# A change to a kernel

A Trainium2 kernel in raw Bass. Each change is traced through the code before it is run; then its result is given, and at the end why.

## The inputs

From the reference program:

~~~python
kernel_name = 'mk_conv_seq_d2_conv_nhwc256_87b617'
~~~

The reference program's inputs, by name, type and shape:

~~~text
x: float32 [4, 64, 64, 256]
L0_conv_norm_g: float32 [256]
L0_conv_norm_b: float32 [256]
L0_conv_in_proj_W: float32 [256, 768]
L0_conv_fwd_xproj_W: float32 [384, 64]
L0_conv_fwd_dt_W: float32 [48, 384]
L0_conv_fwd_dt_b: float32 [384]
L0_conv_fwd_A_log: float32 [384, 8]
L0_conv_fwd_D: float32 [384]
L0_conv_bwd_xproj_W: float32 [384, 64]
L0_conv_bwd_dt_W: float32 [48, 384]
L0_conv_bwd_dt_b: float32 [384]
L0_conv_bwd_A_log: float32 [384, 8]
L0_conv_bwd_D: float32 [384]
L0_conv_dw_kernel: float32 [3, 3, 1, 384]
L0_conv_pw_W: float32 [384, 384]
L0_conv_gate: float32 [384]
L0_conv_out_W: float32 [384, 256]
L0_conv_norm2_g: float32 [256]
L0_conv_norm2_b: float32 [256]
L0_conv_fuse_W1: float32 [256, 512]
L0_conv_fuse_b1: float32 [512]
L0_conv_fuse_W2: float32 [512, 256]
L0_conv_fuse_b2: float32 [256]
L1_conv_Wf: float32 [256, 32]
L1_conv_bf: float32 [32]
L1_conv_Wg: float32 [256, 32]
L1_conv_bg: float32 [32]
L1_conv_Wh: float32 [256, 256]
L1_conv_bh: float32 [256]
L1_conv_Wo: float32 [256, 256]
L1_conv_bo: float32 [256]
L1_conv_gamma: float32 [1]
~~~

## The kernel

This version passes the check below. Parts that the changes do not touch are left out, as marked.

~~~python
from contextlib import ExitStack
import concourse.bass as bass
from concourse import mybir
ALU = mybir.AluOpType
ACT = mybir.ActivationFunctionType
AX = mybir.AxisListType
F32 = mybir.dt.float32
F32R = mybir.dt.float32r
P = 128
B, H, W, C = 4, 64, 64, 256
INNER = 384
STATES = 8
RANK = 48
CK = C // 8
EPS = 1e-5
KB = C // P
CB = INNER // P
TOK = 512
TILES = B * H * W // TOK
PER_IMAGE = H * W // TOK
ROWS = TOK // W
T = 4
SPLIT = 3 * CK
# ... lines 24 to 46 left out
CHAINS = 2 * STATES
# ... lines 48 to 50 left out
QUARTERS = 4
# ... lines 52 to 62 left out
FRONT_BANKS, BACK_BANKS, STATE_BANKS = 3, 2, 3
# ... lines 64 to 80 left out
TILE_LIST = [op for q in range(CHAINS) for op in slot_ops(q)]
TILE_OPS = len(TILE_LIST)
# ... lines 83 to 96 left out
def front_job(tile, step):
    it = iteration_of(tile, step)
    return jobs_before(it) + jobs_of(it).index(step) + 1
def front_bank(tile, step):
    return BANK_OF[step]
def begun_in(it):
    if exact(it) and it == -1:
        return jobs(True, (1,), True)
    return jobs(True, (0,) if exact(it) and it == TILES - 1 else (0, 1), True)
def bank_user_before(tile, step):
    it = iteration_of(tile, step)
    begun = begun_in(it)
    same = [s for s in begun[:begun.index(step)] if BANK_OF[s] == BANK_OF[step]]
# ... lines 110 to 113 left out
    before = begun_in(it - 1) if exact(it) else begun_in(it)
# ... lines 115 to 121 left out
    same = [s for s in BACK_JOBS if s.startswith(BY_DVE) == dve]
    return dve, len(same) * g + same.index(step) + 1
def state_op(k, q, op):
    return TILE_OPS * k + TILE_LIST.index((q, op)) + 1
def chain_done(k, q, op):
    return state_op(k, q, op) if q >= 0 else state_op(k - 1, q + CHAINS, op)
def multiplied(f, d, t):
# ... lines 129 to 134 stand in the diff
        def sb(name, shape, dt=F32):
            return ctx.enter_context(nc.sbuf_tensor(name, shape, dt))
        def sem(name):
# ... lines 138 to 153 stand in the diff
        at = iter(range(n_cols))
        g1_c, b1_c, g2_c, b2_c = ([next(at) for _ in range(KB)] for _ in range(4))
        df_c, db_c, gate_c = ([next(at) for _ in range(CB)] for _ in range(3))
        fb1_c = [next(at) for _ in range(4)]
        bh_c = [next(at) for _ in range(KB)]
        mix = sb("mix", [P, 4, CB])
        diag = sb("mix_diag", [P, 2, CB, P])
        fg_bias = sb("fg_bias", [P, 1])
        in_bias = sb("in_bias", [P, 2 * CB])
        proj_bias = sb("proj_bias", [P, 1])
# ... lines 164 to 170 stand in the diff
        two = sb("two", [64 + RANK, P], F32R)
# ... lines 172 to 191 stand in the diff
        y_tok = sb("y_tok", [P, 2, T, INNER])
        y_ch = sb("y_ch", [P, CB, TOK])
        conv_sb = y_ch
        x_ch = y_ch
        xb = sb("xb", [P, T, C])
# ... lines 197 to 200 left out
        xt = sb("xt", [P, KB, TOK])
        hid = sb("hid", [P, 2 * KB, TOK])
        h2 = hid[:, 0:2, :].rearrange("p i (t c) -> p (i t) c", t=2)
        v_st = hid[:, :, :].bitcast(F32R).rearrange("p (i t) c -> p i t c", i=2)
        fg_hi = sb("fg_hi", [P, TOK], F32R)
        fg_lo = sb("fg_lo", [P, TOK], F32R)
        psF = [ctx.enter_context(nc.psum_tensor(f"psF{i}", [P, 512], F32)) for i in range(FRONT_BANKS)]
        psB = [ctx.enter_context(nc.psum_tensor(f"psB{i}", [P, 512], F32)) for i in range(BACK_BANKS)]
        psS = [ctx.enter_context(nc.psum_tensor(f"psS{i}", [P, 512], F32)) for i in range(STATE_BANKS)]
# ... lines 210 to 214 left out
        bias_raw = dt[0:66, 0, 0, 0:3, :].rearrange("p t c -> p (t c)")[:, 0:2 * INNER + C]
        x_tok = x.rearrange("b (j wr dr) (wc dc) c -> (b j) dr dc wr wc c", wr=ROWS // 2, dr=2, dc=2)
        x_row = x.rearrange("b h w c -> (b h) w c")
        def load_front(sp, f):
            for t in range(T):
                sp.dma_start(xf[:, t, :], x_tok[f, t // 2, t % 2]).then_inc(x_loaded, 16)
            above = 0 if f == 0 else ROWS * f - 1
            below = B * H - 1 if f == TILES - 1 else ROWS * f + ROWS
            sp.dma_start(xf[0:W, T, :], x_row[above]).then_inc(x_loaded, 16)
            sp.dma_start(xf[W:P, T, :], x_row[below]).then_inc(x_loaded, 16)
# ... lines 225 to 228 left out
        def state(q):
            return psS[q % STATE_BANKS if q < CHAINS - 1 else 1][:, 0:INNER]
# ... lines 231 to 233 left out
        front_full = sem("front_full")
        front_out = sem("front_out")
        rates_ok = sem("rates_ok")
        u_mul = sem("u_mul")
        arg_ok = sem("arg_ok")
        acc_ok = sem("acc_ok")
# ... lines 240 to 242 left out
        state_ok = sem("state_ok")
# ... lines 244 to 246 left out
        back_act = sem("back_act")
        fg_high = sem("fg_high")
        v_high = sem("v_high")
        fg_stored = sem("fg_stored")
        v_stored = sem("v_stored")
# ... lines 252 to 257 stand in the diff
                if at in here:
                    yield step, k + at, at
        def iterations(body):
            body(-1, 1, "front")
            body(0, 0, "noback")
            for k in range(1, TILES - 1):
                body(k, k % 2, "all")
            body(TILES - 1, 1, "tail")
            body(TILES, 0, "back")
        block = ctx.enter_context(nc.Block())
# ... lines 268 to 278 stand in the diff
                    sp.wait_ge(back_dve, emptied(g, "fg0")[1])
                    for dst, r0, parts in ((f_d, 0, (fg_hi, fg_hi, fg_lo)), (g_d, CK, (fg_hi, fg_lo, fg_hi))):
                        for i, src in enumerate(parts):
                            sp.dma_start(dst[g, i * CK:(i + 1) * CK, :],
                                         src[r0:r0 + CK, :].bitcast(F32)).then_inc(fg_stored, 16)
                    if not exact(g) or g < TILES - 1:
# ... lines 285 to 287 left out
                    for i in range(2):
                        sp.wait_ge(back_dve, emptied(g, f"v{i}")[1])
                        sp.dma_start(v_d[g, :, 2 * i:2 * i + 2, :], v_st[:, i, :, :].bitcast(F32)).then_inc(v_stored, 16)
            iterations(body)
            sp.wait_ge(res_stored, 16 * TILES)
            sp.wait_ge(fg_stored, 96 * TILES)
            sp.wait_ge(v_stored, 32 * TILES)
        @block.tensor
        def _(pe):
            def turn(out, in_):
                return pe.transpose(out, in_, ident[:, :])
            def front(step, f, par):
# ... lines 300 to 304 left out
                bank = psF[front_bank(f, job)]
                n, user, user_tile = bank_user_before(f, job)
                if n is not None and not (kind == "conv" and step[-1] in "bc"):
                    pe.wait_ge(front_out, n)
# ... lines 309 to 316 left out
                elif kind in ("inx", "z", "proj"):
# ... lines 318 to 321 left out
                    else:
                        outs = bank[:, :].rearrange("p (h n) -> p h n", h=2)
                        src = xnt[:, :, :, 0:TOK // 2]
                        c0 = INNER + int(i or 0) * P
                        wts = xproj_w if kind == "proj" else in_w[:, :, c0:c0 + P]
                    if job in ("proj", "inx0"):
                        pe.wait_ge(front_out, front_job(f, "xnth"))
                    for kb in range(KB):
                        mm = pe.matmul(outs, wts[:, kb, :], src[:, kb], start=kb == 0, stop=kb == KB - 1)
                elif kind == "bct":
                    pe.wait_ge(front_out, front_job(f, "proj"))
                    for t in range(T):
                        mm = turn(bank[:, t * P:(t + 1) * P], proj_sb[:, t * P:(t + 1) * P])
                elif kind == "conv":
                    if step.endswith("a"):
                        pe.sem_inc(conv_begun, 1)
                    if step == "conv0a":
                        pe.wait_ge(front_out, front_job(f, "inx5"))
                        pe.sem_inc(conv_begun, 1)
# ... lines 341 to 353 left out
                    if dy == 2:
                        mm.then_inc(front_full, CB)
                    return
                elif kind == "pw":
                    if i == "0":
                        pe.wait_ge(front_out, front_job(f, "conv2"))
# ... lines 360 to 362 left out
                elif step.startswith("dt"):
                    t = int(step[3])
                    if step == "dtf0":
                        pe.wait_ge(front_out, front_job(f, "proj"))
# ... lines 367 to 379 left out
                    mm.then_inc(front_full, 2)
                    return
                elif kind == "xk":
                    pe.wait_ge(front_out, front_job(f, f"inx{2 * int(i) + 1}"))
                    for t in range(T):
                        mm = turn(bank[:, t * P:(t + 1) * P], x_ch[:, int(i), t * P:(t + 1) * P])
                mm.then_inc(front_full, 1)
            def back(step, g, par):
# ... lines 388 to 397 left out
                if kind == "yt":
                    pe.wait_ge(front_out, front_job(g, f"pw{i}"))
# ... lines 400 to 403 left out
                    if i == 0:
                        pe.wait_ge(state_ok, TILE_OPS * (g + 1))
                        pe.wait_ge(acc_ok, CHAINS * (g + 1))
# ... lines 407 to 428 left out
                elif kind == "w2":
                    if i == 0:
                        pe.wait_ge(back_act, emptied(g, "w13")[1])
                    for t in range(2):
                        for fb in range(2 * KB):
                            t4 = 2 * i + t
                            pe.matmul(bank[:, t * C:(t + 1) * C], hid[:, fb, t4 * P:(t4 + 1) * P],
                                      w2[:, fb, :], start=fb == 0, stop=False)
                        mm = pe.matmul(bank[:, t * C:(t + 1) * C], two[:, :], b2_row, start=False, stop=True)
# ... lines 438 to 442 left out
                elif kind == "fg":
                    if i == 0:
                        pe.wait_ge(back_act, emptied(g, "x1t1")[1])
                    for kb in range(KB):
                        mm = pe.matmul(bank[0:2 * CK, :], fg_w[:, kb, :], xt[:, kb, :],
                                       start=kb == 0, stop=kb == KB - 1)
                elif kind == "v":
                    for t in range(2):
                        for kb in range(KB):
                            t4 = 2 * i + t
# ... lines 453 to 460 stand in the diff
                        front(step, tile, 1 - par if at == 1 else par)
            iterations(body)
        @block.scalar
        def _(act):
            def front(step, f, par):
# ... lines 466 to 469 left out
                if step == "ln1_norm":
                    act.wait_ge(stats1_ok, 4 * f + 4)
                    for i in range(T + 1):
                        last = nc.scalar.activation(xf[:, i, :], xf[:, i, :], ACT.Identity, scale=std1[:, i, :],
# ... lines 474 to 477 left out
                bank = psF[front_bank(f, job)]
                act.wait_ge(front_full, front_job(f, job))
                if job in ("xnt0", "xnt1"):
                    last = nc.scalar.activation(xnt[:, int(job[-1]), :, 0:TOK // 2],
                                                bank[:, :].rearrange("p (h n) -> p h n", h=2), ACT.Copy)
                elif job == "xnth":
                    last = nc.scalar.activation(xnt[:, :, :, TOK // 2:], bank[:, 0:KB * P].rearrange(
# ... lines 485 to 499 left out
                elif job == "bct":
                    if not (exact(f) and f < 2):
                        act.wait_ge(state_ok, TILE_OPS * (f - 1))
# ... lines 503 to 510 left out
                elif job.startswith("dt"):
                    d, t = "fb".index(job[2]), int(job[3])
                    if t == 0 and f > 1:
                        act.wait_ge(u_mul, multiplied(f - 2, d, T - 1))
                        act.wait_ge(arg_ok, CHAINS * (f - 2) + STATES * (d + 1))
# ... lines 516 to 533 left out
                last.then_inc(front_out, 1)
            def back(step, g, par):
# ... lines 536 to 539 left out
                if step == "ln2_norm":
                    act.wait_ge(stats2_ok, 4 * g + 4)
                    if not (exact(g) and g == 0):
                        act.wait_ge(v_stored, 32 * g)
# ... lines 544 to 559 left out
                elif step == "fg0":
                    if not (exact(g) and g == 0):
                        act.wait_ge(fg_stored, 96 * g)
                    nc.scalar.activation(fg_hi[0:2 * CK, :], bank[0:2 * CK, :], ACT.Identity,
                                         bias=fg_bias[0:2 * CK, :]).then_inc(fg_high, 1)
# ... lines 565 to 567 left out
            def turn_rates():
                for d, raw in enumerate((y_tok, u)):
                    act.wait_ge(rates_loaded, 32)
                    src = raw[:, :, :, :].rearrange("p a t c -> p (a t c)").rearrange("p (c n) -> p n c", n=STATES)
                    nc.scalar.activation(rates[:, d, :, :], src, ACT.Exp).then_inc(rates_ok, 1)
            def decays(k, q):
                act.wait_ge(arg_ok, CHAINS * k + q + 1)
                if not (exact(k) and k == 0 and q < STATE_BANKS):
                    act.wait_ge(state_ok, chain_done(k, STATE_BANK_BEFORE.get(q, q - STATE_BANKS), "z3"))
# ... lines 577 to 601 left out
        def _(pool):
            def multiply(f, step, par):
                d, t = "fb".index(step[2]), int(step[3])
                pool.wait_ge(front_out, front_job(f, "dtf3" if d == 0 else "dtb3"))
                if t == 0 and d == 0:
                    pool.wait_ge(front_out, front_job(f, "xk2"))
                if t == 0 and not (exact(f) and f == 0):
                    pool.wait_ge(state_ok, TILE_OPS * f if d == 1 else state_op(f - 1, STATES - 1, "z3"))
                nc.gpsimd.tensor_tensor(u[:, d, t, :], dt[:, par, d, t, :], x_win[:, t, :], ALU.mult).then_inc(u_mul, 1)
            def exponents(k, q, par):
                d, n = q // STATES, q % STATES
                pool.wait_ge(front_out, front_job(k, f"dt{'fb'[d]}3"))
                if not (exact(k) and k == 0 and q < RING):
                    pool.wait_ge(acc_ok, CHAINS * k + q - RING + 1)
                for j in range(1, T):
                    last = nc.gpsimd.tensor_tensor(dec[:, q % RING, j - 1, :], dt[:, par, d, token_of(d, j), :],
                                                   rates[:, d, n, :], ALU.mult)
                last.then_inc(arg_ok, 1)
            def last_step(k, q, par):
                d = q // STATES
# ... lines 622 to 624 left out
                if q == STATES:
                    pool.wait_ge(state_ok, TILE_OPS * k + TILE_LIST.index((1, "e1")) + 1)
                if not (exact(k) and k == 0 and q == 0):
                    pool.wait_ge(acc_ok, CHAINS * k + q)
                pool.wait_ge(state_ok, state_op(k, q, "z3"))
                nc.gpsimd.tensor_tensor(y_tok[:, par, t, :], y_tok[:, par, t, :], dec[:, q % RING, T - 2, :],
                                        ALU.add).then_inc(acc_ok, 1)
            def body(k, par, part):
                for step, tile, at in steps(POOL_ORDER, k, part):
                    if step.startswith("um"):
                        multiply(tile, step, (1 - par) if at else par)
                    elif step.startswith("arg"):
                        exponents(tile, int(step[3:]), (1 - par) if at else par)
                    elif step.startswith("acc"):
# ... lines 639 to 644 stand in the diff
                base = 4 * tile
                if what == "stats":
                    for i in range(n):
                        last = nc.vector.bn_stats(stats[:, i, :], x_in[:, i, :])
                elif what == "mean":
# ... lines 650 to 652 left out
                    dve.sem_inc(apart, 1)
# ... lines 654 to 663 left out
            def front(step, f, par):
                if step.startswith("ln1") and step != "ln1_std":
                    if step == "ln1_stats":
                        dve.wait_ge(x_loaded, 96 * (f + 1))
                    norm_step(step[4:], f, xf, T + 1, stats1, mv1, std1, shift1, stats1_ok, std1_ok, norm1_ok)
                elif step == "gd_mul":
                    dve.wait_ge(front_out, front_job(f, "bct"))
                    nc.vector.tensor_tensor(bcm[:, par, :, :, :], bc[:, par, 0:T:T - 1, :, 0:STATES],
                                            bc[:, par, 0:T:T - 1, :, STATES:2 * STATES], ALU.mult).then_inc(direct_ok, 1)
# ... lines 673 to 676 left out
            def back(step, g, par):
# ... lines 678 to 692 left out
                if step.startswith("v"):
                    dve.wait_ge(v_high, 2 * g + i + 1)
                    nc.vector.tensor_tensor(v_st[:, i, :, C:2 * C], bank[:, :].rearrange("p (t c) -> p t c", t=2),
                                            v_st[:, i, :, 0:C].bitcast(F32), ALU.subtract).then_inc(back_dve, 1)
                    return
                dve.wait_ge(back_full, back_job(g, step))
                if step.startswith("yt"):
                    dve.wait_ge(front_out, front_job(g, f"z{i}"))
# ... lines 701 to 707 left out
            def states(k, par, slot, j):
# ... lines 709 to 711 left out
                def done(q, op):
                    dve.wait_ge(state_ok, state_op(k, q, op))
# ... lines 714 to 718 left out
                def own_term(at):
# ... lines 720 to 723 left out
                    if at == 0:
                        dve.wait_ge(acc_ok, CHAINS * k + STATES)
                    nc.vector.scalar_tensor_tensor(y_tok[:, par, t, :], u[:, d, t, :], coef, y_tok[:, par, t, :],
                                                   ALU.mult, ALU.add).then_inc(state_ok, 1)
                for q, op in part_of_slot(slot, j):
# ... lines 729 to 734 left out
                    if op == "p1":
# ... lines 736 to 741 left out
                        dve.wait_ge(exp_ok, 2 * (CHAINS * k + q) + 1)
                        t0 = token_of(d, 0)
                        nc.vector.scalar_tensor_tensor(s_t, u[:, d, t0, :], scalar(q, t0, "b"), s_t,
                                                       ALU.mult, ALU.mult).then_inc(state_ok, 1)
                    elif kind == "z":
                        done(q, "y2")
                        nc.vector.scalar_tensor_tensor(dec[:, q % RING, T - 2, :], s_t, scalar(q, t, "c"),
                                                       dec[:, q % RING, T - 2, :], ALU.mult,
                                                       ALU.mult).then_inc(state_ok, 1)
                    elif kind == "p":
                        done(q, "y1")
                        dve.wait_ge(exp_ok, 2 * (CHAINS * k + q) + 2)
                        nc.vector.tensor_tensor(s_t, s_t, dec[:, q % RING, step - 1, :],
                                                ALU.mult).then_inc(state_ok, 1)
                    elif kind == "s":
                        done(q, f"p{step}")
                        nc.vector.scalar_tensor_tensor(s_t, u[:, d, t, :], scalar(q, t, "b"), s_t,
                                                       ALU.mult, ALU.add).then_inc(state_ok, 1)
                    else:
                        y_t = y_tok[:, par, t, :]
                        done(q, f"s{step}")
                        if q == 0:
                            nc.vector.tensor_scalar(y_t, s_t, scalar(q, t, "c"), None, ALU.mult).then_inc(state_ok, 1)
                        else:
                            y_before(q, step)
                            nc.vector.scalar_tensor_tensor(y_t, s_t, scalar(q, t, "c"), y_t,
                                                           ALU.mult, ALU.add).then_inc(state_ok, 1)
            def finish_weights():
                parts = [(bias_row[r0:r0 + 2, 0:n], bias_raw[r0:r0 + 2, 0:n], r0)
                         for r0, n in ((0, 2 * INNER + C), (64, 2 * INNER))]
# ... lines 772 to 787 left out
                for cb in range(CB):
                    for tap in range(9):
                        last = nc.vector.tensor_scalar(conv_w[:, cb, tap, :], eye[:, :], taps[:, cb, tap:tap + 1], None,
                                                       ALU.mult)
                for kind in range(2):
                    for cb in range(CB):
# ... lines 794 to 801 stand in the diff
                        back(step, tile, 1 - par)
                    else:
                        front(step, tile, 1 - par if at == 1 else par)
                    if tile == 0 and step == "ln1_shift":
                        finish_weights()
            iterations(body)
FIRST_LOADS, FIRST_VECTORS = 5, 6
def prepare(nc, w, m):
    ctx = ExitStack()
    with ctx:
        def sem(name):
            return ctx.enter_context(nc.semaphore(name))
        wh, wo, wh_t = (m["hid"][:, i, :].rearrange("p (b c) -> p b c", b=KB) for i in range(3))
        bh_rep = m["hid"][:, 3, 0:KB * P].rearrange("p (b c) -> p b c", b=KB)
        bo_bc = m["hid"][:, 3, KB * P:KB * P + C]
        in_raw = m["gel"][:, :, :].rearrange("p cb n -> p (cb n)").rearrange("p (kb n) -> p kb n", kb=KB)
        in_g = m["q_sb"][:, :, :].rearrange("p cb n -> p (cb n)").rearrange("p (kb n) -> p kb n", kb=KB)
        in_gt = m["x_win"][:, 0:CB, 0:KB * P]
        xproj_raw = m["xt"][:, 0, 0:CB * P].rearrange("p (cb n) -> p cb n", cb=CB)
# ... lines 821 to 824 left out
        ps, psB, psD = m["psF"], m["psB"], m["psS"]
# ... lines 826 to 849 left out
        for cb in range(CB):
            for i in range(QUARTERS):
                o0, c0 = CK * ((i + cb) % QUARTERS), cb * P + CK * i
# ... lines 853 to 867 left out
        with nc.Block() as block:
# ... lines 869 to 885 left out
            def _(pool):
# ... lines 887 to 902 left out
                nc.gpsimd.memset(m["edge"][:, 2 * PER_IMAGE - 1:2 * TILES:2 * PER_IMAGE], 0.0).then_inc(built, 1)
# ... lines 904 to 947 left out
            def _(dve):
# ... lines 949 to 955 left out
                nc.vector.tensor_copy(m["in_w"][:, :, :], in_g)
# ... lines 957 to 963 left out
                nc.vector.tensor_copy(m["in_bias"][:, :], psB[0][:, 0:2 * CB]).then_inc(split_done_dve, 1)
# ... lines 965 to 973 left out
                nc.vector.tensor_copy(m["xproj_w"][:, :, :], xproj_ps)
                nc.vector.tensor_reduce(m["eye"][:, :], ident[:, :].rearrange("p (i c) -> p c i", i=QUARTERS), AX.X,
# ... lines 976 to 979 left out
                nc.vector.tensor_tensor(mix[:, 3, :], col[:, f0:f0 + CB], col[:, b0:b0 + CB], ALU.add).then_inc(dve_ok, 1)
                dve.wait_ge(dve_ok, 2)
                nc.vector.tensor_tensor(mix[:, 2, :], mix[:, 3, :], mix[:, 0, :], ALU.mult).then_inc(split_done_dve, 1)
                nc.vector.tensor_tensor(m["mixed_bias"][:, :], m["in_bias"][:, 0:CB], mix[:, 0, :], ALU.mult)
# ... lines 984 to 986 left out
                nc.vector.tensor_tensor(bo_bc, bo_bc, ps[2][:, 0:C], ALU.add).then_inc(dve_ok, 1)
# ... lines 988 to 991 left out
KEYS = PER_IMAGE * T
QT = TOK // P
MAX_STEPS = 26
MAX_AT = {}
for _r in range(KEYS):
# ... lines 997 to 1003 stand in the diff
def layer1(nc, keep, f_d, g_d, v_d, xres_d, out):
    ctx = ExitStack()
    with ctx:
        def sb(name, shape, dt=F32):
            return ctx.enter_context(nc.sbuf_tensor(name, shape, dt))
        def ps(name):
            return ctx.enter_context(nc.psum_tensor(name, [P, 512], F32))
# ... lines 1011 to 1025 stand in the diff
        o_ch = sb("o_ch", [P, KB, TOK])
        total = sb("total", [P, QT])
        ps_o = [ps(f"ps_o{i}") for i in range(KB)]
        ps_s = [ps(f"ps_s{i}") for i in range(2)]
# ... lines 1030 to 1040 stand in the diff
        max_ok = sem("max_ok")
        bcast_ok = sem("bcast_ok")
        s_full = sem("s_full")
        ph_ok = sem("ph_ok")
        probs_ok = sem("probs_ok")
        pl_ok = sem("pl_ok")
        acc_ok = sem("acc_ok")
# ... lines 1048 to 1058 left out
        def chunks(eng, body):
            def pair(img, h, at=("mid", "mid")):
                for par in range(2):
                    body(PER_IMAGE * img + 2 * h + par, par, img, PER_IMAGE // 2 * img + h, at[par])
            final = PER_IMAGE // 2 - 1
            pair(0, 0, ("first", "mid"))
# ... lines 1065 to 1069 left out
                    pair(img, h)
                pair(img, final, ("before", "turn"))
            with eng.Fori(0, final) as h:
                pair(B - 1, h)
            pair(B - 1, final, ("late", "last"))
# ... lines 1075 to 1085 stand in the diff
                    n = KEYS * c + m
                    pool.wait_ge(probs_ok, n + 1 + AHEAD)
                    pool.wait_ge(lo_done[1], n + 1)
                    nc.gpsimd.tensor_tensor(pl[:, m % DEPTH, :], probs[:, m % DEPTH, :],
                                            ph[:, m % DEPTH, :].bitcast(F32), ALU.subtract).then_inc(pl_ok, 1)
                    if m in RES_AT:
                        qt = RES_AT.index(m)
                        pool.wait_ge(res_loaded[par], 16 * (half + 1))
                        nc.gpsimd.tensor_tensor(res[:, par, qt, :], res[:, par, qt, :], keep["res_bc"][:, :],
# ... lines 1095 to 1097 left out
        def _(sp):
            def load_keys_max(img):
                sp.dma_start(f_max[0:SPLIT, :, :].bitcast(F32),
                             f_d[bass.ds(img * PER_IMAGE, PER_IMAGE)].rearrange("j r n -> r j n")
                             ).then_inc(fmax_loaded, 16)
            def load_keys_values(img, j):
                sp.dma_start(f_st[0:SPLIT, j, :].bitcast(F32), f_d[img * PER_IMAGE + j]).then_inc(kv_loaded[j], 16)
                for part, dst in ((slice(0, C), vh[:, T * j:T * j + T, :]), (slice(C, 2 * C), vl[:, T * j:T * j + T, :])):
                    sp.dma_start(dst.bitcast(F32), v_d[img * PER_IMAGE + j, :, :, part]).then_inc(kv_loaded[j], 16)
            def load_queries(c, par):
                sp.dma_start(gq[par][0:SPLIT, :].bitcast(F32), g_d[c]).then_inc(g_loaded[par], 16)
            def load_res(c, par):
                sp.dma_start(res[:, par, :, :], xres_d[c]).then_inc(res_loaded[par], 16)
# ... lines 1111 to 1122 stand in the diff
                    sp.wait_ge(turn_out, QT * c + QT)
                    store(c - 1, 1 - par)
                    sp.wait_ge(out_stored, 16 * T * c)
                if at != "last":
                    load_res(c + 1, 1 - par)
                if at == "before":
                    sp.wait_ge(max_full, KEYS * (c + 2))
                    load_keys_max(img + 1)
                for j in range(PER_IMAGE - 1 if at == "turn" else 0):
                    sp.wait_ge(lo_done[1], KEYS * c + T * j + T + DEPTH)
                    load_keys_values(img + 1, j)
                if at not in ("late", "last"):
                    sp.wait_ge(s_full, KEYS * c + KEYS)
                    load_queries(c + 2, par)
                if at == "turn":
                    sp.wait_ge(lo_done[1], KEYS * (c + 1) + DEPTH)
                    load_keys_values(img + 1, PER_IMAGE - 1)
            chunks(sp, body)
            c = B * PER_IMAGE - 1
            sp.wait_ge(turn_out, QT * c + 2 * QT)
            store(c, 1)
            sp.wait_ge(out_stored, 16 * T * (c + 1))
        @block.tensor
        def _(pe):
# ... lines 1147 to 1156 stand in the diff
                          start=True, stop=True).then_inc(max_full, 1)
            def spread_max(c):
                pe.wait_ge(max_ok, 4 * c + 3)
                for qt in range(QT):
                    mm = pe.transpose(ps_m[0][:, qt * P:(qt + 1) * P], shift_hl[:, qt, :], ident[:, :])
                mm.then_inc(bcast_ok, 1)
            def scores(c, par, img, m):
                if m == 0:
                    pe.wait_ge(max_ok, 4 * c + 4)
                if m % T == 0:
                    pe.wait_ge(kv_loaded[m // T], 48 * (img + 1))
                pe.wait_ge(probs_ok, KEYS * c + m - 2 + 1 + AHEAD)
                pe.matmul(ps_s[m % 2][:, :], f_st[:, m // T, m % T * P:(m % T + 1) * P], gq[par][:, :],
                          start=True, stop=True).then_inc(s_full, 1)
            def values_high(c, m, cb):
                if cb == 0:
                    pe.wait_ge(ph_ok, KEYS * c + m + 1)
                if m == 0:
                    pe.wait_ge(o_out[cb], c + 1)
                for v in (vh, vl):
                    mm = pe.matmul(ps_o[cb][:, :], v[:, m, cb * P:(cb + 1) * P], ph[:, m % DEPTH, :],
                                   start=m == 0 and v is vh, stop=False)
                if cb == KB - 1:
                    mm.then_inc(hi_done, 1)
            def values_low(c, m, cb):
                if cb == 0:
                    pe.wait_ge(pl_ok, KEYS * c + m + 1 + DEPTH)
                pe.matmul(ps_o[cb][:, :], vh[:, m, cb * P:(cb + 1) * P], pl[:, m % DEPTH, :],
                          start=False, stop=m == KEYS - 1).then_inc(lo_done[cb], 1)
            def sum_keys(c):
                pe.wait_ge(sums_out, c + 2)
                pe.wait_ge(turn_out, QT * c + QT)
# ... lines 1189 to 1191 left out
            def turn_half(c, half):
# ... lines 1193 to 1196 left out
                else:
                    pe.wait_ge(turn_out, QT * c + QT // 2 + QT)
                for i in range(QT // 2):
                    qt = QT // 2 * half + i
# ... lines 1201 to 1209 left out
            def body(c, par, img, half, at):
                for m in range(KEYS):
                    ending = m == KEYS - 1
                    if m > 0:
                        values_high(c, m, 0)
                    if at != "first":
                        finish(c - 1, m)
                    if m + AHEAD < KEYS:
                        scores(c, par, img, m + AHEAD)
                    elif at != "last":
                        scores(c + 1, 1 - par, img + 1 if at == "turn" else img, m + AHEAD - KEYS)
                    if at != "last":
                        for r in MAX_AT.get(m, []):
                            scores_max(c + 1, 1 - par, half + par, r, img + 1 if at == "turn" else None)
                        if m == MAX_SPREAD:
                            spread_max(c + 1)
                    if m == 0:
                        values_high(c, m, 0)
                    if not ending:
                        values_high(c, m, 1)
                    for cb in range(KB):
                        if ending and cb == 1:
                            values_high(c, m, 1)
                        if m > 0:
                            values_low(c, m - 1, cb)
                        if ending:
                            values_low(c, m, cb)
            pe.sem_inc(hi_done, DEPTH)
# ... lines 1238 to 1247 stand in the diff
            for m in range(TURN_AT[-1] + 1):
                finish(B * PER_IMAGE - 1, m)
        @block.scalar
        def _(act):
            act.sem_inc(probs_ok, AHEAD)
            act.sem_inc(o_out[0], 1)
            act.sem_inc(sums_out, 1)
            def take_o(c):
                act.wait_ge(lo_done[0], KEYS * c + KEYS + DEPTH)
                act.wait_ge(turn_full, 2 * c + 2)
                nc.scalar.activation(o_ch[:, 0, :], ps_o[0][:, :], ACT.Copy).then_inc(o_out[0], 1)
            def take_sums(c):
                act.wait_ge(acc_ok, KEYS * c + KEYS + DEPTH)
# ... lines 1261 to 1263 left out
            def body(c, par, img, half, at):
                for m in range(KEYS):
                    n = KEYS * c + m
                    if m == 1 and at != "first":
                        take_o(c - 1)
                    if m == AHEAD and at != "first":
# ... lines 1270 to 1274 left out
                    act.wait_ge(acc_ok, n + 1)
# ... lines 1276 to 1280 left out
        def _(dve):
            def reduce_max(c, r):
                dve.wait_ge(max_full, KEYS * c + r + 1)
                qt, kc = r // PER_IMAGE, r % PER_IMAGE
                nc.vector.tensor_reduce(part_max[:, qt, kc:kc + 1], ps_m[r % 2][:, :], AX.X, ALU.max).then_inc(max_out, 1)
            def shift_parts(c):
                row, hi, lo = ps_t[:, 0:QT], shift_hl[:, :, 96], shift_hl[:, :, 97]
                dve.wait_ge(max_out, KEYS * (c + 1) + 2)
                if not (exact(c) and c == 0):
                    dve.wait_ge(turn_out, QT * (c - 1) + QT)
                    dve.wait_ge(bcast_ok, c)
                nc.vector.tensor_reduce(row, part_max[:, :, :], AX.X, ALU.max, negate=True).then_inc(max_ok, 1)
# ... lines 1293 to 1296 left out
            def shift_rows(c, par):
                dve.wait_ge(bcast_ok, c + 1)
                nc.vector.tensor_copy(gq[par][96:P, :], ps_m[0][96:P, :]).then_inc(max_ok, 1)
            def add_keys(c, m):
                n = KEYS * c + m
                dve.wait_ge(probs_ok, n + 1 + AHEAD)
                if m == 0:
                    dve.wait_ge(sums_out, c + 1)
                    nc.vector.tensor_copy(ps_a[:, :], probs[:, m % DEPTH, :]).then_inc(acc_ok, 1)
                else:
                    dve.wait_ge(acc_ok, n + DEPTH)
                    nc.vector.tensor_tensor(ps_a[:, :], probs[:, m % DEPTH, :], ps_a[:, :], ALU.add).then_inc(acc_ok, 1)
            def take_o(c):
                dve.wait_ge(lo_done[1], KEYS * c + KEYS + DEPTH)
                dve.wait_ge(turn_full, 2 * c + 2)
                nc.vector.tensor_copy(o_ch[:, 1, :], ps_o[1][:, :]).then_inc(o_out[1], 1)
            def invert(c):
                dve.wait_ge(sum_full, c + 1)
                if not (exact(c) and c == 0):
                    dve.wait_ge(turn_out, QT * c + QT)
# ... lines 1317 to 1319 left out
                nc.vector.reciprocal(ps_t[:, 0:QT], total[:, :]).then_inc(total_ok, 1)
                dve.wait_ge(total_ok, 3 * c + 2)
                nc.vector.tensor_scalar(total[:, :], ps_t[:, 0:QT], gamma_sb[:, 0:1], None, ALU.mult).then_inc(total_ok, 1)
            def write_out(c, par, half):
                dve.wait_ge(turn_full, 2 * c + half + 1 + 2)
                if half == 0:
                    dve.wait_ge(total_ok, 3 * c + 3)
                    dve.wait_ge(res_ok, QT * c + QT)
                for i in range(QT // 2):
                    qt = QT // 2 * half + i
                    nc.vector.scalar_tensor_tensor(res[:, par, qt, :], ps_t[:, i * C:(i + 1) * C], total[:, qt:qt + 1],
                                                   res[:, par, qt, :], ALU.mult, ALU.add).then_inc(turn_out, 1)
# ... lines 1332 to 1336 left out
            def body(c, par, img, half, at):
                if at != "first":
                    take_o(c - 1)
                for m in range(KEYS):
                    if at != "last":
                        for r in MAX_AT.get(m, []):
                            reduce_max(c + 1, r)
                    add_keys(c, m)
                    if at != "first":
                        finish(c - 1, m, 1 - par)
                    if at != "last":
                        if m == MAX_REDUCE:
# ... lines 1349 to 1360 stand in the diff
            chunks(dve, body)
            take_o(B * PER_IMAGE - 1)
            for m in range(TURN_AT[-1] + 1):
                finish(B * PER_IMAGE - 1, m, 1)
def exact_zero(v):
    return isinstance(v, int) and v == 0
def build(nc, x, w, out):
    f_d = nc.dram_tensor("keys_d", [TILES, SPLIT, TOK], F32, kind="Internal").ap()
    g_d = nc.dram_tensor("queries_d", [TILES, SPLIT, TOK], F32, kind="Internal").ap()
    v_d = nc.dram_tensor("values_d", [TILES, P, T, 2 * C], F32, kind="Internal").ap()
    xres_d = nc.dram_tensor("residual_d", [TILES, P, T, C], F32, kind="Internal").ap()
    with ExitStack() as ctx:
        keep = {
            "ident": ctx.enter_context(nc.sbuf_tensor("ident", [P, P], F32)),
# ... lines 1375 to 1381 stand in the diff
       'bwd_dt_W', 'bwd_dt_b', 'bwd_A_log', 'bwd_D', 'dw_kernel', 'pw_W', 'gate', 'out_W', 'norm2_g', 'norm2_b',
       'fuse_W1', 'fuse_b1', 'fuse_W2', 'fuse_b2']
_L1 = ['Wf', 'bf', 'Wg', 'bg', 'Wh', 'bh', 'Wo', 'bo', 'gamma']
def kernel(**inputs):
# ... lines 1386 to 1392 left out
    for short, name in names.items():
        a = _np.ascontiguousarray(inputs[name])
        arrays[f"in_{name}_dram"] = a
        args[short] = nc.dram_tensor(f"in_{name}_dram", a.shape, _mybir.dt.from_np(a.dtype), kind="ExternalInput").ap()
    out = nc.dram_tensor("out_0_dram", (B, H, W, C), F32, kind="ExternalOutput").ap()
# ... lines 1398 to 1400 left out
~~~

## The check

Each version is built for the chip and then run in the instruction-level simulator with its race detector on. The run must end, and the outputs must be finite and agree with the reference within bounds. A version can fail by a data race, a semaphore race, a deadlock, NaN or inf, wrong values, a read of memory that it has not written, or a refusal by the build. The simulator fills memory that was never written with NaN and refuses most reads of bytes that still belong to an earlier tile.

## Change 1, to the kernel above

~~~diff
--- before.py
+++ after.py
@@ -129,6 +129,15 @@
     return 2 * T * f + T * d + t + 1
 def token_of(d, j):
     return j if d == 0 else T - 1 - j
+def spread_out(counts):
+    first, here = 0, {}
+    for step, n in counts:
+        here[step] = range(first, first + n)
+        first += n
+    assert first == PER_IMAGE * T
+    return here
+EARLY_PE = spread_out([("h2t0", 8), ("w10", 4), ("w11", 4), ("w12", 4), ("w13", 4), ("w20", 8)])
+EARLY_DVE = spread_out([("ln2_rstd", 4), ("w20", 28)])
 def layer0(nc, keep, x, w, f_d, g_d, v_d, xres_d):
     ctx = ExitStack()
     with ctx:
@@ -138,16 +147,18 @@
             return ctx.enter_context(nc.semaphore(name))
         gamma_sb = keep["gamma"]
         ident, ones = keep["ident"], keep["ones"]
-        in_w = sb("in_w", [P, KB, 2 * INNER])
-        xproj_w = sb("xproj_w", [P, KB, P])
-        dt_w = sb("dt_w", [P, INNER])
-        pw_w = sb("pw_w", [P, CB, INNER])
+        def over(name, other, words, shape):
+            return nc.alloc_sbuf_tensor_at(name, [P] + shape, F32, offset=keep["place"][other] + 4 * words)
+        in_w = over("in_w", "keys_max", 0, [KB, 2 * INNER])
+        xproj_w = over("xproj_w", "values_high", 7680, [KB, P])
+        dt_w = over("dt_w", "values_low", 6144, [INNER])
+        pw_w = over("pw_w", "values_low", 7040, [CB, INNER])
         out_w = sb("out_w", [P, CB, C])
         w1 = sb("w1", [P, KB, 2 * C])
         w2 = sb("w2", [P, 2 * KB, C])
         fg_w = sb("fg_w", [P, KB, 2 * CK])
         value_w = sb("value_w", [P, KB, C])
-        conv_w = sb("conv_w", [P, CB, 9, CK])
+        conv_w = over("conv_w", "keys", 3072, [CB, 9, CK])
         eye = sb("eye", [P, CK])
         n_cols = 4 * KB + 3 * CB + 4 + KB
         col = sb("col", [P, n_cols])
@@ -164,7 +175,7 @@
         mixed_bias = sb("mixed_bias", [P, CB])
         halo_bias = sb("halo_bias", [P, CB, 2 * TILES])
         eps = sb("eps", [P, 1])
-        rates = sb("rates", [P, 2, STATES, INNER])
+        rates = over("rates", "values_high", 0, [2, STATES, INNER])
         bias_row = sb("bias_row", [64 + RANK, 2 * INNER + C], F32R)
         dtb_row = bias_row[:, 0:2 * INNER].rearrange("p (d c) -> p d c", d=2)
         b2_row = bias_row[:, 2 * INNER:]
@@ -172,20 +183,20 @@
         taps = sb("taps", [P, CB, 9])
         edge = sb("edge", [P, 2 * TILES])
         res_bc = keep["res_bc"]
-        xf = sb("xf", [P, T + 1, C])
+        xf = over("xf", "keys_max", 2816, [T + 1, C])
         stats1 = sb("stats1", [P, T + 1, 6])
         mv1 = sb("mv1", [P, T + 1, 2])
         std1 = sb("std1", [P, T + 1, 1])
         shift1 = sb("shift1", [P, T + 1, 1])
-        xnt = sb("xnt", [P, KB, 2, TOK // 2 + W])
+        xnt = over("xnt", "keys_max", 1536, [KB, 2, TOK // 2 + W])
         xp = sb("xp", [P, 2, CB, ROWS + 2, W + 2])
-        proj_sb = sb("proj_sb", [P, TOK])
-        bc = sb("bc", [P, 2, T, 2, 2 * STATES])
+        proj_sb = over("proj_sb", "values_low", 6528, [TOK])
+        bc = over("bc", "values_high", 7936, [2, T, 2, 2 * STATES])
         bcm = sb("bcm", [P, 2, 2, 2, STATES])
         direct = sb("direct", [P, 2, 2, 2, 1])
-        dt = sb("dt", [P, 2, 2, T, INNER])
-        x_win = sb("x_win", [P, T, INNER])
-        u = sb("u", [P, 2, T, INNER])
+        dt = over("dt", "values_low", 0, [2, 2, T, INNER])
+        x_win = over("x_win", "values_high", 6144, [T, INNER])
+        u = over("u", "keys", 0, [2, T, INNER])
         q_sb = sb("q_sb", [P, CB, TOK])
         gel = sb("gel", [P, CB, TOK])
         dec = sb("dec", [P, RING, T - 1, INNER])
@@ -252,6 +263,8 @@
         res_stored = sem("res_stored")
         apart = sem("apart")
         conv_begun = sem("conv_begun")
+        early_full = sem("early_full")
+        early_out = sem("early_out")
         def steps(order, k, part):
             here = {"front": (1,), "noback": (0, 1), "all": (-1, 0, 1), "tail": (-1, 0), "back": (-1,)}[part]
             for step, at in map(target, order):
@@ -268,11 +281,27 @@
         @block.sync
         def _(sp):
             load_back(sp, 0)
+            def load_next_layer():
+                sp.wait_ge(front_full, front_job(TILES - 1, "z2"))
+                sp.wait_ge(fg_stored, 96 * PER_IMAGE)
+                sp.dma_start(keep["queries"][0:SPLIT, :].bitcast(F32), g_d[0]).then_inc(keep["queries_loaded"], 16)
+                for j in range(PER_IMAGE):
+                    sp.dma_start(keep["keys_max"][0:SPLIT, j, :].bitcast(F32), f_d[j]).then_inc(keep["part_loaded"][j], 16)
+                sp.wait_ge(state_ok, TILE_OPS * TILES)
+                sp.wait_ge(arg_ok, CHAINS * TILES)
+                sp.wait_ge(front_full, front_job(TILES - 1, "pw2"))
+                sp.wait_ge(v_stored, 32 * PER_IMAGE)
+                for j in range(PER_IMAGE):
+                    sp.dma_start(keep["keys"][0:SPLIT, j, :].bitcast(F32), f_d[j]).then_inc(keep["kv_loaded"][j], 16)
+                    for name, c0 in (("values_high", 0), ("values_low", C)):
+                        sp.dma_start(keep[name][:, j * T:j * T + T, :].bitcast(F32), v_d[j, :, :, c0:c0 + C]).then_inc(keep["kv_loaded"][j], 16)
             def body(k, par, part):
                 g = k - 1
                 if part in ("all", "front", "noback") and not (exact(k) and k + 2 > TILES - 1):
                     sp.wait_ge(front_full, front_job(k + 1, "xnth"))
                     load_front(sp, k + 2)
+                if part == "back":
+                    load_next_layer()
                 if part in ("all", "tail", "back"):
                     sp.wait_ge(back_dve, emptied(g, "w21")[1])
                     sp.dma_start(xres_d[g], xb[:, :, :]).then_inc(res_stored, 16)
@@ -453,8 +482,23 @@
                             mm = pe.matmul(bank[:, t * C:(t + 1) * C], xt[:, kb, t4 * P:(t4 + 1) * P],
                                            value_w[:, kb, :], start=kb == 0, stop=kb == KB - 1)
                 mm.then_inc(back_full, 1)
+            def early_max(r):
+                if r == 0:
+                    pe.wait_ge(keep["queries_loaded"], 16)
+                if r < PER_IMAGE:
+                    pe.wait_ge(keep["part_loaded"][r], 16)
+                if r < FRONT_BANKS:
+                    pe.wait_ge(front_out, front_job(TILES - 1, "pw2"))
+                else:
+                    pe.wait_ge(early_out, r - FRONT_BANKS + 1)
+                qt, j = r // PER_IMAGE, r % PER_IMAGE
+                pe.matmul(psF[r % FRONT_BANKS][:, :], keep["queries"][0:SPLIT, qt * P:(qt + 1) * P],
+                          keep["keys_max"][0:SPLIT, j, :], start=True, stop=True).then_inc(early_full, 1)
             def body(k, par, part):
                 for step, tile, at in steps(PE_ORDER, k, part):
+                    if part == "back":
+                        for r in EARLY_PE.get(step, []):
+                            early_max(r)
                     if is_back(step):
                         back(step, tile, 1 - par)
                     else:
@@ -639,6 +683,11 @@
                         last_step(tile, int(step[3:]), (1 - par) if at else par)
             pool.wait_ge(rates_ok, 2)
             iterations(body)
+            pool.wait_ge(state_ok, TILE_OPS * TILES)
+            pool.wait_ge(front_full, front_job(TILES - 1, "pw2"))
+            nc.gpsimd.memset(keep["keys"][96:P, :, :].bitcast(F32), 0.0).then_inc(keep["const_ok"], 1)
+            pool.wait_ge(keep["const_ok"], 1)
+            nc.gpsimd.memset(keep["keys"][96:98, :, :].bitcast(F32), 1.0).then_inc(keep["const_ok"], 1)
         @block.vector
         def _(dve):
             def norm_step(what, tile, x_in, n, stats, mv, std, shift, ok, std_ok, norm_ok):
@@ -794,8 +843,16 @@
                         last = nc.vector.tensor_scalar(diag[:, kind, cb, :], ident[:, :], mix[:, 1 + kind, cb:cb + 1],
                                                        None, ALU.mult)
                 last.then_inc(taps_ok, 1)
+            def early_reduce(r):
+                dve.wait_ge(early_full, r + 1)
+                qt, j = r // PER_IMAGE, r % PER_IMAGE
+                nc.vector.tensor_reduce(keep["part_max"][:, qt, j:j + 1], psF[r % FRONT_BANKS][:, :], AX.X,
+                                        ALU.max).then_inc(early_out, 1)
             def body(k, par, part):
                 for step, tile, at in steps(DVE_ORDER, k, part):
+                    if part == "back":
+                        for r in EARLY_DVE.get(step, []):
+                            early_reduce(r)
                     if step.startswith("st"):
                         states(k, par, int(step[2:]) // PIECES, int(step[2:]) % PIECES)
                     elif is_back(step) or step.startswith("ln2"):
@@ -997,7 +1054,6 @@
     MAX_AT.setdefault(_r * MAX_STEPS // KEYS, []).append(_r)
 MAX_REDUCE, MAX_SPREAD, MAX_ROWS = MAX_STEPS, MAX_STEPS + 2, MAX_STEPS + 2
 AHEAD = 2
-NO_IMAGE = "first"
 DEPTH = 4
 SUMS_AT, TURN_AT = 2, (4, 6)
 RES_AT = (4, 8, 12, 16)
@@ -1011,15 +1067,12 @@
         def sem(name):
             return ctx.enter_context(nc.semaphore(name))
         ident, ones, gamma_sb = keep["ident"], keep["ones"], keep["gamma"]
-        f_max = sb("f_max", [P, PER_IMAGE, TOK], F32R)
-        f_st = sb("f_st", [P, PER_IMAGE, TOK], F32R)
-        vh = sb("vh", [P, KEYS, C], F32R)
-        vl = sb("vl", [P, KEYS, C], F32R)
-        gq = [sb(f"gq{i}", [P, TOK], F32R) for i in range(2)]
+        f_max, f_st, vh, vl = keep["keys_max"], keep["keys"], keep["values_high"], keep["values_low"]
+        gq = [keep["queries"], sb("gq1", [P, TOK], F32R)]
         probs = sb("probs", [P, DEPTH, TOK])
         ph = sb("ph", [P, DEPTH, TOK], F32R)
         pl = sb("pl", [P, DEPTH, TOK], F32R)
-        part_max = sb("part_max", [P, QT, PER_IMAGE])
+        part_max = keep["part_max"]
         shift_hl = sb("shift_hl", [P, QT, P])
         res = sb("res", [P, 2, QT, C])
         sums = sb("sums", [P, TOK])
@@ -1030,11 +1083,10 @@
         ps_m = [ps(f"ps_m{i}") for i in range(2)]
         ps_a = ps("ps_a")
         ps_t = ps("ps_t")
-        const_ok = sem("const_ok")
+        const_ok = keep["const_ok"]
         fmax_loaded = sem("fmax_loaded")
-        part_loaded = [sem(f"part_loaded{j}") for j in range(PER_IMAGE)]
-        kv_loaded = [sem(f"kv_loaded{j}") for j in range(PER_IMAGE)]
-        g_loaded = [sem(f"g_loaded{i}") for i in range(2)]
+        kv_loaded = keep["kv_loaded"]
+        g_loaded = [keep["queries_loaded"], sem("g_loaded1")]
         res_loaded = [sem(f"res_loaded{i}") for i in range(2)]
         max_full = sem("max_full")
         max_out = sem("max_out")
@@ -1075,11 +1127,7 @@
         block = ctx.enter_context(nc.Block())
         @block.gpsimd
         def _(pool):
-            nc.gpsimd.memset(f_st[96:P, :, :].bitcast(F32), 0.0).then_inc(const_ok, 1)
-            pool.wait_ge(const_ok, 1)
             nc.gpsimd.memset(shift_hl[:, :, :], 0.0).then_inc(const_ok, 1)
-            pool.wait_ge(const_ok, 2)
-            nc.gpsimd.memset(f_st[96:98, :, :].bitcast(F32), 1.0).then_inc(const_ok, 1)
             pool.sem_inc(pl_ok, DEPTH)
             def body(c, par, img, half, at):
                 for m in range(KEYS):
@@ -1111,12 +1159,7 @@
             def store(c, par):
                 for t in range(T):
                     sp.dma_start(out_tok[c, t // 2, t % 2], res[:, par, t, :]).then_inc(out_stored, 16)
-            load_queries(0, 0)
-            for j in range(PER_IMAGE):
-                sp.dma_start(f_max[0:SPLIT, j, :].bitcast(F32), f_d[j]).then_inc(part_loaded[j], 16)
             load_queries(1, 1)
-            for j in range(PER_IMAGE):
-                load_keys_values(0, j)
             load_res(0, 0)
             def body(c, par, img, half, at):
                 if at != "first":
@@ -1147,10 +1190,8 @@
             def scores_max(c, par, half, r, keys):
                 if r == 0:
                     pe.wait_ge(g_loaded[par], 16 * (half + 1))
-                    if keys is not None and keys is not NO_IMAGE:
+                    if keys is not None:
                         pe.wait_ge(fmax_loaded, 16 * keys)
-                if keys is NO_IMAGE and r < PER_IMAGE:
-                    pe.wait_ge(part_loaded[r], 16)
                 pe.wait_ge(max_out, KEYS * c + r + 1)
                 qt, kc = r // PER_IMAGE, r % PER_IMAGE
                 pe.matmul(ps_m[r % 2][:, :], gq[par][0:SPLIT, qt * P:(qt + 1) * P], f_max[0:SPLIT, kc, :],
@@ -1238,10 +1279,8 @@
             for cb in range(KB):
                 pe.sem_inc(lo_done[cb], DEPTH)
             pe.sem_inc(turn_full, 2)
-            for r in range(KEYS):
-                scores_max(0, 0, 0, r, NO_IMAGE)
+            pe.sem_inc(max_full, KEYS)
             spread_max(0)
-            pe.wait_ge(const_ok, 3)
             for m in range(AHEAD):
                 scores(0, 0, 0, m)
             chunks(pe, body)
@@ -1349,12 +1388,10 @@
                             shift_parts(c + 1)
                         if m == MAX_ROWS:
                             shift_rows(c + 1, 1 - par)
-            dve.sem_inc(max_out, 2)
+            dve.sem_inc(max_out, KEYS + 2)
             dve.sem_inc(acc_ok, DEPTH)
             dve.sem_inc(o_out[1], 1)
             dve.sem_inc(turn_out, QT)
-            for r in range(KEYS):
-                reduce_max(0, r)
             dve.wait_ge(const_ok, 3)
             shift_parts(0)
             shift_rows(0, 0)
@@ -1375,7 +1412,21 @@
             "ones": ctx.enter_context(nc.sbuf_tensor("ones", [P, P], F32)),
             "gamma": ctx.enter_context(nc.sbuf_tensor("gamma_sb", [P, 1], F32)),
             "res_bc": ctx.enter_context(nc.sbuf_tensor("res_bc", [P, C], F32)),
+            "queries": ctx.enter_context(nc.sbuf_tensor("queries", [P, TOK], F32R)),
+            "part_max": ctx.enter_context(nc.sbuf_tensor("part_max", [P, T, PER_IMAGE], F32)),
+            "queries_loaded": ctx.enter_context(nc.semaphore("queries_loaded")),
+            "part_loaded": [ctx.enter_context(nc.semaphore(f"part_loaded{j}")) for j in range(PER_IMAGE)],
+            "kv_loaded": [ctx.enter_context(nc.semaphore(f"kv_loaded{j}")) for j in range(PER_IMAGE)],
+            "const_ok": ctx.enter_context(nc.semaphore("const_ok")),
         }
+        shapes = {"keys_max": [PER_IMAGE, TOK], "keys": [PER_IMAGE, TOK],
+                  "values_high": [KEYS, C], "values_low": [KEYS, C]}
+        sizes = [4 * a * b for a, b in shapes.values()]
+        space = nc.sbuf_base
+        ctx.enter_context(nc.sbuf_tensor("space", [P, sum(sizes) // 4], F32))
+        keep["place"] = {name: space + sum(sizes[:i]) for i, name in enumerate(shapes)}
+        for name, shape in shapes.items():
+            keep[name] = nc.alloc_sbuf_tensor_at(name, [P] + shape, F32R, offset=keep["place"][name])
         layer0(nc, keep, x, w, f_d, g_d, v_d, xres_d)
         layer1(nc, keep, f_d, g_d, v_d, xres_d, out)
 _L0 = ['norm_g', 'norm_b', 'in_proj_W', 'fwd_xproj_W', 'fwd_dt_W', 'fwd_dt_b', 'fwd_A_log', 'fwd_D', 'bwd_xproj_W',
~~~

### Trace

1. Hunks in order.
- `spread_out`, `EARLY_PE`, `EARLY_DVE` spread 32 indices `r` over back steps.
- `over()` places `in_w`, `xnt`, `xf` on `keys_max`; `u`, `conv_w` on `keys`; `rates`, `x_win`, `xproj_w`, `bc` on `values_high`; `dt`, `dt_w`, `proj_sb`, `pw_w` on `values_low`.
- New semaphores `early_full`, `early_out`.
- SP: `load_next_layer()` in part "back".
- PE: `early_max` into `psF[r % 3]`.
- Pool: two memsets on `keys`, on `const_ok`.
- DVE: `early_reduce` into `part_max`.
- layer1: buffers and semaphores come from `keep`; the first loads, the `f_st` memsets, the first max pass and `pe.wait_ge(const_ok, 3)` go; `max_full` is preset by KEYS, `max_out` by KEYS + 2.
- build: `space`, 4 × 16 KiB, with four F32R aliases.

2. Layout in words. Regions: 4096, 4096, 8192, 8192 words (8×512 and 32×256), so 16+16+32+32 = 96 KiB; step 1's "4 × 16 KiB" is corrected here.
- `keys_max`: `in_w` 0–1536, `xnt` 1536 + 2·2·320 = 2816, `xf` 2816 + 1280 = 4096.
- `keys`: `u` 0–3072, `conv_w` 3072 + 864 = 3936.
- `values_high`: `rates` 0–6144, `x_win` to 7680, `xproj_w` to 7936, `bc` (256) to 8192.
- `values_low`: `dt` 0–6144, `dt_w` to 6528, `proj_sb` to 7040, `pw_w` (1152) to 8192.

Nothing overlaps within layer0. The moved buffers total 4096 + 3936 + 8192 + 8192 = 24416 words against 24576, so growth is 640 B plus `queries` 2048 B and `part_max` 128 B. The full total cannot be formed, since `RING` and lines 197–200 are left out.

3. Do the loads into `queries` and `keys_max` race? They follow `front_full >= front_job(31, "z2")` and `fg_stored >= 768`. SP has issued the stores of tiles 0 to 30 by then, and ACT waited `fg_stored >= 96 * g` before rewriting `fg_hi`, with g up to 30 ahead of SP's wait on `emptied(30, "fg0")`. So `f_d[0..7]` and `g_d[0]` had landed, and the counter stands far above 768. `in_w` and `xnt` are read by the inx, z and proj matmuls; the Trainium skill's page "PSUM — Partial Sum Buffer" states that matmuls complete in program order, so "z2" covers them if it is the last such job. `PE_ORDER` is left out. ACT's writes of `xf` and `xnt` precede those matmuls through `front_out` ("xnth").

4. Second group of loads, after `state_ok >= TILE_OPS * 32`, `arg_ok >= 512`, "pw2", `v_stored >= 256`. `u` and `bc` are read by the states (`state_ok`); `dt` and `rates` by `exponents` (`arg_ok`); `dt` and `x_win` by `multiply`, whose `u` the states consume; `pw_w` and `conv_w` by PE up to "pw2". The dt matmuls read `proj_sb` and `dt_w` and precede `multiply` through `front_out`. SP's DMA writes `keys[0:96]` and Pool's memsets write `keys[96:128]`, which are disjoint partitions. Pool's first memset waits the same `state_ok` and "pw2", and the second waits `const_ok >= 1`. ACT's decays and the "yt" step are partly left out; the printed yt lines read `y_tok`-side buffers, which did not move.

5. `early_max` and `early_reduce`. r = 0, 1, 2 wait `front_out >= front_job(31, "pw2")`; r = 3 waits `early_out >= 1` (reduce 0 freed bank 0); r = 31 waits 29 (reduce 28, bank 1). `part_loaded[r]` is waited for r < 8 and covers later r on the same `j`. One question: is "pw2" the last front job of tile 31? If a z, xk or dt evacuation came later, banks could clash; the job list is left out.

Deadlock? PE's r = 0..7 stand before "h2t0". r = 7 needs reduce 4, which DVE issues before its "w20" step. DVE's reduces 0..3 stand before "ln2_rstd" and need only PE's r ≤ 3, where r = 3 needs reduce 0. DVE then finishes ln2 and reaches reduces 4..31, each waiting `early_full`; PE's r up to 31 come before its "w20" and, from r = 12 on, depend on h2t/w1 steps emptied by ACT (`back_act`). A cycle arises only if DVE has a step before "w20" that needs a PE job after "h2t0"; `DVE_ORDER` is not printed. SP's waits in `load_next_layer` depend only on iteration 31, so they pass.

6. layer1 counts. `max_full` preset 32, `max_out` preset 34. `scores_max(1, r=0)` waits `max_out >= 33`, met by the preset; r = 2 waits 35, the first `reduce_max(1, 0)`, which frees `ps_m[0]`. `reduce_max(1, 0)` waits `max_full >= 33`, the first real matmul. `shift_parts(0)` waits `max_out >= 34`, met at once; `part_max` was written on DVE in the previous block. These equal the old totals (32 matmuls; 2 + 32 reduces).

`kv_loaded[j]` reaches 16 + 32 = 48 in layer0, matching `48 * (img + 1)` at img 0. `g_loaded[0]` reaches 16 in layer0; the next use, `scores_max(2, par 0, half 1)`, waits 32 after `load_queries(2, 0)`.

7. The removed `pe.wait_ge(const_ok, 3)`. `const_ok` gets 2 in layer0 and 1 from the `shift_hl` memset. DVE waits 3, then `shift_parts(0)` raises `max_ok`; `spread_max(0)` waits `max_ok >= 3` and `scores(0, .., 0)` waits 4. So PE's reads of `shift_hl` and `f_st[96:128]` are ordered behind both memsets through DVE. `gq[0][96:P]` is written by `shift_rows(0, 0)` before that wait is met.

8. Do reads find bytes under their own name? `keys_max[0:96]` is written by DMA under that name and only `[0:SPLIT]` is read. `keys` has rows 0–95 from DMA and 96–127 from the memsets, all 8×512 words. `values_high` and `values_low` get all 128 partitions, rows 4j..4j+4 for j = 0..7. `xf[0:64, 4]` and `xf[64:128, 4]` cover the halo row. `bias_raw` stays a view of `dt`. `turn_rates` reads all of `u`, loaded in left-out lines, and `prepare` reaches `x_win` through `m`, under the same name. `space` itself is never read. The aliases are F32R and written through `.bitcast(F32)` on SP, so no cast is asked of HWDGE. Whether `nc.sbuf_base` is the address given to `space` is builder behaviour that the Trainium skill does not say.

9. DMAs across the block end. `kv_loaded` loads issued in layer0 are waited in layer1 by `scores`; `values_high` follows `ph_ok`, which descends from those scores for the same key tile.

10. Weighing. No printed line gives a certain fault. Possible ones rest on unseen orders: a front job after "pw2" or "z2", the placement of `space`, and the small SBUF growth. The riskiest new access is the overwrite of `keys`, `values_high` and `values_low` while layer0 reads them, closed by `sp.wait_ge(state_ok, TILE_OPS * TILES)` with the `arg_ok` and "pw2" waits. The version is expected to pass.

Verdict before the run: it passes the check (chance of passing: 62 in 100).

### Result

The version failed with a data race.

~~~text
RaceCondition: Serialization hazard (Pool instruction with Q7 core 6 writing SBUF partitions 96-111 then Pool instruction with Q7 core 0 writing SBUF partitions 96-111): the earlier instruction is Pool instruction #2322 and engine Pool is only synchronized with Pool instructions through #2321 when the current instruction issues; two Q7 cores both reading, or both writing, the same 16 SBUF partitions at the same time can corrupt data and hang the Pool engine (seen on trn2 hardware). Make the Pool engine wait for the earlier instruction's completion before it issues the current one.
Earlier instruction:
I-23150 :  PL TensorTensor wait:S[state_ok]>=3648 out=[dt.float32@y_tok_set+1536:[[3072, 128], [1, 384]]] in=[dt.float32@y_tok_set+1536:[[3072, 128], [1, 384]], dt.float32@dec_set+4224:[[4608, 128], [1, 384]]] op=AluOpType.add  update:S[acc_ok]++1
Current instruction:
I-23153 :  PL Memset wait:S[front_full]>=992 out=[dt.float32@keys_50_set+393216:[[4096, 32], [1, 4096]]] mode=Const constant=0  update:S[const_ok]++1
~~~

## Trying a fix

The message sets Pool #2322, the `y_tok` add of `last_step`, against `memset(keep["keys"][96:P, ...])`. Cores are counted from an operand's start partition: in the add, which starts at partition 0, core 6 writes partitions 96–111; in the memset, core 0 does. `state_ok` at 3648 is also the add's own wait, so the new wait on it is met before the add finishes, and `front_full` at 992 says nothing of Pool. A repair can wait for the add itself. It increments `acc_ok` once per chain, so the last count is `CHAINS * TILES` = 512. Step 4 checked only the data. The change also drops a wait between the 96:98 memset and that of `shift_hl`, whose cores 0 and 6 pair alike; `const_ok >= 2` restores it, rather than relying on the block's end.

~~~diff
--- before.py
+++ after.py
@@ -686,4 +686,5 @@
             pool.wait_ge(state_ok, TILE_OPS * TILES)
             pool.wait_ge(front_full, front_job(TILES - 1, "pw2"))
+            pool.wait_ge(acc_ok, CHAINS * TILES)
             nc.gpsimd.memset(keep["keys"][96:P, :, :].bitcast(F32), 0.0).then_inc(keep["const_ok"], 1)
             pool.wait_ge(keep["const_ok"], 1)
@@ -1128,4 +1129,5 @@
         @block.gpsimd
         def _(pool):
+            pool.wait_ge(const_ok, 2)
             nc.gpsimd.memset(shift_hl[:, :, :], 0.0).then_inc(const_ok, 1)
             pool.sem_inc(pl_ok, DEPTH)
~~~

The 512th `acc_ok` increment belongs to the last add, so the first memset starts only after that add's writes have landed. Pool has issued every add by then, so the wait cannot deadlock. The two keys memsets supply `const_ok` 2 before layer1, and its total of 3 is unchanged. What remains is a second fault hidden by the first: a left-out reader of an overlaid buffer, or a front job after "pw2". That is a moderate risk. Chance of passing: 77 in 100.

The patched version passed the check.

The passing run confirms `acc_ok` at 512 as the missing order. The patch cures the fault by waiting for the add itself, though it was not run on a chip. The whole overlay and early pass stay; the first memset now waits for the last add. The `const_ok` hunk may not be needed: the block boundary may already order that pair. The older `state_ok` wait adds nothing, with the patch or without it, since the last add made it on the same queue. The try's "says nothing of Pool" is too wide: `front_full` at 992 bears on older Pool work through ACT's `u_mul` and `arg_ok` waits on tile `f - 2`, but it does not cover the last add.

## Why change 1 failed

The rule is the message's: two Q7 cores must not both read, or both write, the same 16 SBUF partitions at once, even in different tensors. The Trainium skill's page "GPSIMD Engine Reference" states that consecutive Pool instructions are no barrier between cores.

In the passing kernel the memset was the first Pool instruction of layer1's block, so it was likely ordered by the block boundary. The message reports corruption and hangs on trn2 hardware.

The trace in hindsight. Step 4 closed the memset with "Pool's first memset waits the same `state_ok` and "pw2"". That left its order behind its predecessor on Pool to program order. The same step says that the printed "yt" lines read `y_tok`-side buffers, but those lines hold only waits, so that claim had no printed support.

A memset on `[96:P]` directly behind a 128-partition Pool write, with no new wait that names `acc_ok`, was the place to ask whether the earlier Pool instruction had completed.

Step 10 ranked the DMA overwrite as the riskiest access and left this pair out. Its "No printed line gives a certain fault" was false, since the add, the memset and the waits between them are all printed. `POOL_ORDER` is left out, so that the add comes last is taken from the message; no printed wait on Pool asks `acc_ok` for more than 511. Step 5's condition for a cycle was too narrow: PE's r = 7 waits for reduce 4 before "h2t0" itself, so a DVE step between "ln2_rstd" and "w20" that needs "h2t0" would deadlock too. The possible faults that it did list, a front job after "pw2" or "z2", the placement of `space` and the SBUF growth, did not stop the patched version. The layout sums (24416 against 24576 words) and the layer1 counts (32, 34, 48) recount correctly.

To carry over. When two Pool compute instructions start at different partitions, so that different cores both read, or both write, the same 16 partitions, check that the later one is ordered behind the completion of the earlier one, for example by a wait on its semaphore, even when the two touch different tensors. Program order on Pool is not enough.
